# A change to a kernel

A Trainium2 kernel in raw Bass. Each change is traced through the code before it is run; then its result is given, and at the end why.

## The inputs

From the reference program:

~~~python
kernel_name = 'mk_xattn_ffn_d1_seqx_r4_2ed512'
~~~

The reference program's inputs, by name, type and shape:

~~~text
x: float32 [128, 128, 256]
ctx_1024: float32 [128, 128, 256]
L0_xattn_Wq: float32 [256, 256]
L0_xattn_Wk: float32 [256, 256]
L0_xattn_Wv: float32 [256, 256]
L0_xattn_Wo: float32 [256, 256]
L0_ffn_shared_up: float32 [2, 128, 256]
L0_ffn_shared_down: float32 [2, 256, 128]
L0_ffn_routed_up: float32 [16, 128, 256]
L0_ffn_routed_down: float32 [16, 256, 128]
L0_ffn_router_w: float32 [16, 256]
~~~

## The kernel

This version passes the check below.

~~~python
import concourse.bass as bass
from concourse import mybir
from contextlib import ExitStack
F32 = mybir.dt.float32
F32R = mybir.dt.float32r
BF16 = mybir.dt.bfloat16
F16 = mybir.dt.float16
ALU = mybir.AluOpType
ACT = mybir.ActivationFunctionType
AX = mybir.AxisListType
P = 128
B, S, E = 128, 128, 256
KC = E // P
NH, HD = 16, 16
GT = 4
G = B // GT
T = GT * P
NSH, NRT, TOPK, EH = 2, 16, 4, 128
NX = NSH + NRT
VP = HD + 1
VW = 3 * VP
NP3 = 3
HC = NH // KC
TERMS = [(0, 0), (0, 1), (0, 2), (1, 0), (1, 1), (2, 0)]
SROWS = len(TERMS) * HD
STACK_DMAS = len(TERMS) + NP3
SCALE = 1.0 / HD ** 0.5
EPS = 1e-5
ORDER = """
S0 LN1+ d d GT- TA0 u TB0 u XN+ PV0 u d OT0 u OP0
S1 d d TA1 u TB1 d u PV1 XT2_0 u XT+ d OT1 XD+ RT0 u OP1
S2 Q0+ d d TA2 u Q1+ TB2 d u PV2 XT2_1 u d CTX+ OT2 RT1 u OP2
S3 d d TA3 u TB3 d u PV3 XT2_2 u K0+ d OT3 K1+ RT2 u OP3
d V0+ XT2_3 V1+ d RT3 d FE ROUTE U0 FIN U1
""".split()
def steps():
    up, down, out = 2, 0, []
    for w in ORDER:
        if w == "u":
            out.append(("UP", up, -1))
            up += 1
        elif w == "d":
            out.append(("DN", down, -1))
            down += 1
        elif w in ("FE", "FIN"):
            out.append((w, 0, -1))
        elif w in ("U0", "U1"):
            out.append(("UP", int(w[1]), 0))
        else:
            far = {"+": 1, "-": -1}.get(w[-1], 0)
            w = w.rstrip("+-")
            name, n = (w, 0) if w in ("CTX", "GT", "LN1", "XN", "XT", "XD", "ROUTE") else (w[:-1].rstrip("_"), int(w[-1]))
            out.append((name, n, far))
    assert up == NX and down == NX
    return out
STEP = steps()
FRONT = [e for e in STEP if e[2] == 1]
PROLOGUE = [(name, n, 0) for name, n, _ in FRONT]
FIRST = [e for e in STEP if e[2] != -1]
LAST = [e for e in STEP if e[2] != 1]
DRAIN = [e for e in STEP if e[2] == -1]
QBANK = 0
BANKS_OF = {"K": lambda n: [n], "V": lambda n: [2 + n], "XT": lambda n: [0, 1], "Q": lambda n: [QBANK + n],
            "S": lambda n: [0, 1, 2, 3], "TA": lambda n: [0, 1], "TB": lambda n: [2, 3], "PV": lambda n: [0, 1],
            "OT": lambda n: [2], "OP": lambda n: [3], "XT2": lambda n: [2], "RT": lambda n: [3],
            "GT": lambda n: [2], "FIN": lambda n: [0, 1]}
def uses(stages, b):
    return [(name, n) for name, n, _ in stages if name in BANKS_OF and b in BANKS_OF[name](n)]
class Uses:
    def __init__(self, stages, before):
        self.order = [uses(stages, b) for b in range(4)]
        self.before = before
    def nth(self, b, stage, n):
        return self.before[b] + self.order[b].index((stage, n)) + 1
def fills(*lists):
    return [sum(len(uses(x, b)) for x in lists) for b in range(4)]
def program(nc, x, ctx_t, wq, wk, wv, wo, sup, sdn, rup, rdn, rw, parts_dram, out):
    es = ExitStack()
    with es:
        def sb(name, shape, dt=F32):
            return es.enter_context(nc.sbuf_tensor(name, shape, dt))
        def sem(name):
            return es.enter_context(nc.semaphore(name))
        ident = sb("ident", [P, P])
        neg_half = sb("neg_half", [P, GT])
        sel = sb("sel", [P, NRT], F32R)
        self32 = sb("self32", [P, NRT])
        wp = [sb(f"wp{k}", [P, 4, KC, E], F32R) for k in "hl"]
        wu = [sb(f"wu{k}", [P, KC, NX, EH], F32R) for k in "hl"]
        wd = [sb(f"wd{k}", [P, NX, E], F32R) for k in "hl"]
        wr = sb("wr", [P, KC, NRT])
        xin = sb("xin", [P, GT, E])
        xy = [sb(f"xy{p}", [P, GT, E]) for p in range(2)]
        cg = sb("cg", [P, KC, T])
        at = [sb(f"at{k}", [P, KC, T], F32R) for k in "hl"]
        xn = sb("xn", [P, 2, E])
        qk = sb("qk", [P, KC, GT, NP3, P], BF16)
        stack = sb("stack", [P, 2, 2, NH, P], BF16)
        rest = sb("rest", [P, 2, T])
        vp = sb("vp", [P, GT, NH, VW], BF16)
        pr = sb("pr", [P, NH, P])
        ph = sb("ph", [P, NH, P], F16)
        pl = sb("pl", [P, NH, P], F16)
        od = sb("od", [P, NH, VP])
        o = sb("o", [P, NH, HD])
        ot = [sb(f"ot{k}", [P, KC, P], F32R) for k in "hl"]
        xn2 = sb("xn2", [P, E])
        t32 = sb("t32", [P, KC, P])
        x2 = [[sb(f"x2{k}{p}", [P, KC, T], F32R) for k in "hl"] for p in range(2)]
        gt = sb("gt", [P, T], F32R)
        act = sb("act", [P, 3, T])
        hh = sb("hh", [P, 3, T], F32R)
        hl = sb("hl", [P, 3, T], F32R)
        st1, mv1, ve1, rs1 = sb("st1", [P, GT, 6]), sb("mv1", [P, GT, 2]), sb("ve1", [P, GT]), sb("rs1", [P, GT])
        st2, mv2, ve2, rs2 = sb("st2", [P, 6]), sb("mv2", [P, 2]), sb("ve2", [P, 1]), sb("rs2", [P, 1])
        mx, nm, rd = sb("mx", [P, NH]), sb("nm", [P, NH]), sb("rd", [P, NH])
        lg, lm, nlm = sb("lg", [P, GT, NRT]), sb("lm", [P, GT, 8]), sb("nlm", [P, GT])
        rsum, rrec = sb("rsum", [P, GT]), sb("rrec", [P, GT])
        prob = sb("prob", [P, GT, NRT + TOPK])
        top = sb("top", [P, GT, 8])
        struck = sb("struck", [P, GT, NRT + TOPK])
        gate = sb("gate", [P, GT, NRT])
        pad = sb("pad", [P, 1])
        gs = sb("gs", [P, GT, 2 * NRT], F32R)
        A = [es.enter_context(nc.psum_tensor(f"A{b}", [P, 512], F32)) for b in range(4)]
        U = es.enter_context(nc.psum_tensor("U", [P, 512], F32))
        W = es.enter_context(nc.psum_tensor("W", [P, 512], F32))
        FB = [es.enter_context(nc.psum_tensor(f"F{c}", [P, 512], F32)) for c in range(KC)]
        w_in = [sem(f"w_in{k}") for k in range(2)]
        router_in = sem("router_in")
        w_hi = sem("w_hi")
        w_split = sem("w_split")
        const0 = sem("const0")
        const = sem("const")
        sel_set = sem("sel_set")
        dve_const = sem("dve_const")
        pool_set = sem("pool_set")
        x_in, x_res = sem("x_in"), sem("x_res")
        ctx_in = sem("ctx_in")
        stored = sem("stored")
        fillA = [sem(f"fillA{b}") for b in range(4)]
        drainA = [sem(f"drainA{b}") for b in range(4)]
        ctx_hi, ctx_lo = sem("ctx_hi"), sem("ctx_lo")
        hi_part = [sem(f"hi_part{k}") for k in range(2)]
        mid_part = [sem(f"mid_part{k}") for k in range(2)]
        parts = [sem(f"parts{k}") for k in range(2)]
        qk_out = sem("qk_out")
        stacked = [sem(f"stacked{k}") for k in range(2)]
        ln1_st, ln1_mv, ln1_ve, ln1_rs = sem("ln1_st"), sem("ln1_mv"), sem("ln1_ve"), sem("ln1_rs")
        xn_ready, xn_used = sem("xn_ready"), sem("xn_used")
        xt_hi = sem("xt_hi")
        mx_ready, nm_ready, p_hi = sem("mx_ready"), sem("nm_ready"), sem("p_hi")
        od_ready, rd_ready, o_ready, ot_hi = sem("od_ready"), sem("rd_ready"), sem("o_ready"), sem("ot_hi")
        ln2_st, ln2_mv, ln2_ve, ln2_rs = sem("ln2_st"), sem("ln2_mv"), sem("ln2_ve"), sem("ln2_rs")
        xn2_ready, x2_hi, x2_lo = sem("xn2_ready"), sem("x2_hi"), sem("x2_lo")
        rt_step, rt_exp = sem("rt_step"), sem("rt_exp")
        gate_set = sem("gate_set")
        gates = sem("gates")
        KR = 8
        upF, gelu, bcast, gated = sem("up_filled"), sem("gelu_done"), sem("bcast_filled"), sem("w_drained")
        h_hi, h_lo, dn_done = sem("h_hi"), sem("h_lo"), sem("dn_done")
        f_evict = sem("f_evict")
        block = es.enter_context(nc.Block())
        NP = 6
        stage = [pr[:, :, :].rearrange("p a b -> p (a b)"), stack[:, 0, :, :, :].rearrange("p s h t -> p (s h t)").bitcast(F32)]
        def weight_pieces():
            c = "(c p)"
            pieces = [[((k, k * KC * E), w.rearrange(f"{c} n -> p c n", p=P), lambda t, k=k: t[:, k, :, :], (KC, E))
                       for k, w in enumerate((wq, wk, wv, wo))]]
            pieces.append([((0, 0), sup.rearrange(f"{c} s e -> p c (s e)", p=P),
                            lambda t: t[:, :, 0:NSH, :].rearrange("p c s e -> p c (s e)"), (KC, NSH * EH)),
                           ((1, KC * NSH * EH), sdn, lambda t: t[:, 0:NSH, :], (NSH, E))])
            half = NRT // 2
            for k in range(2):
                pieces.append([((0, 0), rup.rearrange(f"{c} r e -> p c r e", p=P)[:, :, k * half:(k + 1) * half, :]
                                .rearrange("p c r e -> p c (r e)"),
                                lambda t, k=k: t[:, :, NSH + k * half:NSH + (k + 1) * half, :]
                                .rearrange("p c r e -> p c (r e)"), (KC, half * EH))])
            for k in range(2):
                pieces.append([((1, 0), rdn[:, k * half:(k + 1) * half, :],
                                lambda t, k=k: t[:, NSH + k * half:NSH + (k + 1) * half, :], (half, E))])
            return pieces
        PIECES = weight_pieces()
        TARGET = [lambda m: wp, lambda m: wd if m else wu, lambda m: wu, lambda m: wu, lambda m: wd, lambda m: wd]
        def staged(n, off, shape):
            a, b = shape
            return stage[n % 2][:, off:off + a * b].rearrange("p (a b) -> p a b", a=a)
        def tiles(ap):
            return ap.rearrange("p (i t) -> p i t", i=GT)
        def wait(eng, s, v):
            if isinstance(v, int) and v <= 0:
                return
            eng.wait_ge(s, v)
        def wait_apart(s, v):
            nc.vector.wait_ge(s, v)
            nc.vector.memset(pad[:, :], 0.0)
        def wait_filled(eng, u, b, stg, n):
            eng.wait_ge(fillA[b], u.nth(b, stg, n))
        def wait_drained(eng, u, b, stg, n):
            eng.wait_ge(drainA[b], u.nth(b, stg, n))
        def wait_free(eng, u, b, stg, n):
            wait(eng, drainA[b], u.nth(b, stg, n) - 1)
        lead, each = fills(PROLOGUE, FIRST), fills(STEP)
        def before(g):
            return [a + (g - 1) * k for a, k in zip(lead, each)]
        def run_steps(eng, stage_parts):
            def walk(stages, g, p, before):
                u = Uses(stages, before)
                for name, n, far in stages:
                    if name in stage_parts:
                        stage_parts[name](g + far, (p + far) % 2, n, u)
            walk(PROLOGUE, 0, 0, [0] * 4)
            walk(FIRST, 0, 0, fills(PROLOGUE))
            walk(STEP, 1, 1, before(1))
            with eng.Fori(0, (G - 4) // 2) as i:
                walk(STEP, i * 2 + 2, 0, before(i * 2 + 2))
                walk(STEP, i * 2 + 3, 1, before(i * 2 + 3))
            walk(STEP, G - 2, 0, before(G - 2))
            walk(LAST, G - 1, 1, before(G - 1))
            walk(DRAIN, G, 0, [a + k for a, k in zip(before(G - 1), fills(LAST))])
        @block.sync
        def _(sp):
            for n in range(NP):
                if n >= 2:
                    sp.wait_ge(w_split, n - 1)
                for (_, off), src, _, shape in PIECES[n]:
                    sp.dma_start(staged(n, off, shape), src).then_inc(w_in[n % 2], 16)
            sp.dma_start(wr[:, :, :], rw.rearrange("(c p) r -> p c r", p=P)).then_inc(router_in, 16)
            def load_x(row):
                sp.dma_start(xin[:, :, :], x[bass.ds(row, GT), :, :].rearrange("b s e -> s b e")).then_inc(x_in, 16)
            def keep_x(p):
                sp.dma_start(xy[p][:, :, :], xin[:, :, :]).then_inc(x_res, 16)
            def load_ctx(token):
                sp.dma_start(cg[:, :, :], ctx_t[:, bass.ds(token, T)].rearrange("(c p) t -> p c t", p=P)).then_inc(ctx_in, 16)
            def store(f, p, u):
                for k in range(2):
                    wait_drained(sp, u, k, "FIN", 0)
                    sp.dma_start(out[bass.ds(f * GT + 2 * k, 2), :, :].rearrange("b s e -> s b e"),
                                 xy[p][:, 2 * k:2 * k + 2, :]).then_inc(stored, 16)
            def next_ctx(g):
                sp.wait_ge(ctx_lo, g)
                load_ctx(g * T)
            def next_x(g, p, normalised=False, load=True):
                if not normalised:
                    sp.wait_ge(xn_ready, g * GT)
                keep_x(p)
                if load:
                    sp.wait_ge(x_res, g * 16)
                    load_x(g * GT)
            def keep_parts(g, p, what):
                for c in range(KC):
                    sp.wait_ge(parts[c], g * 3 + what + 1)
                    sp.dma_start(parts_dram[what][p][c, :, :, :, :, :].rearrange("i q d h t -> (d h) (i q) t"),
                                 qk[:, c, :, :, :].rearrange("p i q t -> p (i q) t")).then_inc(qk_out, 16)
            def load_stack(g, p, i):
                def rows(what, parts_, at_):
                    n = len(parts_) * HD
                    src = parts_dram[what][p][:, i, parts_[0]:parts_[-1] + 1, :, :, :]
                    sp.dma_start(stack[at_ * HD:at_ * HD + n, what, i % 2, :, :].rearrange("r (c h) t -> r c (h t)", c=KC),
                                 src.rearrange("c q d h t -> (q d) c (h t)")).then_inc(stacked[i % 2], 16)
                for k, (q, _) in enumerate(TERMS):
                    rows(0, [q], k)
                k = 0
                while k < len(TERMS):
                    n = 1
                    while k + n < len(TERMS) and TERMS[k + n][1] == TERMS[k][1] + n:
                        n += 1
                    rows(1, [t[1] for t in TERMS[k:k + n]], k)
                    k += n
            def front(g, p):
                keep_parts(g, p, 0)
                keep_parts(g, p, 1)
            def first_stacks(g, p, u=None):
                sp.wait_ge(qk_out, (g + 1) * 2 * KC * 16)
                for i in range(2):
                    if u is not None and STEP.index(("S", 2 + i, 0)) > STEP.index(("K", 0, 1)):
                        wait_filled(sp, u, 3, "S", 2 + i)
                    load_stack(g, p, i)
            def last_stacks(g, p, u):
                for i in range(2):
                    wait_filled(sp, u, 3, "S", i)
                    load_stack(g, p, 2 + i)
            def step(g, p, load=True):
                u = Uses(STEP, before(g))
                last_stacks(g, p, u)
                front(g + 1, 1 - p)
                first_stacks(g + 1, 1 - p, u)
                store(g - 1, 1 - p, u)
                sp.wait_ge(stored, g * 32)
                if load:
                    next_ctx(g + 2)
                next_x(g + 2, 1 - p, normalised=True, load=load)
            load_x(0)
            load_ctx(0)
            next_x(1, 0)
            front(0, 0)
            next_ctx(1)
            first_stacks(0, 0)
            u0 = Uses(FIRST, fills(PROLOGUE))
            last_stacks(0, 0, u0)
            next_x(2, 1)
            front(1, 1)
            next_ctx(2)
            first_stacks(1, 1, u0)
            step(1, 1)
            with sp.Fori(0, (G - 4) // 2) as i:
                step(i * 2 + 2, 0)
                step(i * 2 + 3, 1)
            step(G - 2, 0, load=False)
            u1 = Uses(LAST, before(G - 1))
            last_stacks(G - 1, 1, u1)
            store(G - 2, 0, u1)
            store(G - 1, 1, Uses(DRAIN, [a + k for a, k in zip(before(G - 1), fills(LAST))]))
            sp.wait_ge(stored, 32 * G)
        @block.tensor
        def _(pe):
            mm, tr = nc.tensor.matmul, nc.tensor.transpose
            def three(dst, wh, wl, mh, ml, first=True, last=True):
                passes = [(w(c), m(c)) for c in range(KC) for w, m in ((wh, mh), (wh, ml), (wl, mh))]
                for k, (w, m) in enumerate(passes):
                    ins = mm(dst, w, m, start=first and k == 0, stop=last and k == len(passes) - 1)
                return ins
            def proj(which, c_out):
                return [lambda c, k=k: wp[k][:, which, c, c_out * P:(c_out + 1) * P] for k in range(2)]
            def K(g, p, c, u):
                if c == 0:
                    pe.wait_ge(ctx_hi, g + 1)
                    pe.wait_ge(ctx_lo, g + 1)
                wait_free(pe, u, c, "K", c)
                three(A[c][:, :], *proj(1, c), lambda k: at[0][:, k, :], lambda k: at[1][:, k, :]).then_inc(fillA[c], 1)
            def V(g, p, n, u):
                wait_free(pe, u, 2 + n, "V", n)
                for k in range(2):
                    tok = slice((2 * n + k) * P, (2 * n + k + 1) * P)
                    ins = three(A[2 + n][:, k * E:(k + 1) * E],
                                lambda c: at[0][:, c, tok], lambda c: at[1][:, c, tok],
                                lambda c: wp[0][:, 2, c, :], lambda c: wp[1][:, 2, c, :])
                ins.then_inc(fillA[2 + n], 1)
            def XT(g, p, n, u):
                wait_free(pe, u, 0, "XT", 0)
                wait_free(pe, u, 1, "XT", 0)
                for i in range(GT):
                    pe.wait_ge(xn_ready, g * GT + i + 1)
                    for c in range(KC):
                        ins = tr(A[c][:, i * P:(i + 1) * P], xn[:, i % 2, c * P:(c + 1) * P], ident[:, :])
                        if i == GT - 1:
                            ins.then_inc(fillA[c], 1)
                        if c == KC - 1 and i < GT - 1:
                            ins.then_inc(xn_used, 1)
            def Q(g, p, c, u):
                if c == 0:
                    wait_drained(pe, u, 0, "XT", 0)
                    wait_drained(pe, u, 1, "XT", 0)
                b = QBANK + c
                wait_free(pe, u, b, "Q", c)
                three(A[b][:, :], *proj(0, c), lambda k: at[0][:, k, :], lambda k: at[1][:, k, :]).then_inc(fillA[b], 1)
            def Sc(g, p, i, u):
                pe.wait_ge(stacked[i % 2], (g * 2 + i // 2 + 1) * STACK_DMAS * 16)
                for b in range(4):
                    wait_free(pe, u, b, "S", i)
                    for k in range(4):
                        ins = mm(A[b][:, k * P:(k + 1) * P], stack[0:SROWS, 0, i % 2, 4 * b + k, :],
                                 stack[0:SROWS, 1, i % 2, 4 * b + k, :], start=True, stop=True)
                    ins.then_inc(fillA[b], 1)
            def transposes(u, stg, banks, i):
                for b in banks:
                    wait_free(pe, u, b, stg, i)
                    for k in range(4):
                        ins = tr(A[b][:, k * P:(k + 1) * P], pr[:, 4 * b + k, :], ident[:, :])
                    ins.then_inc(fillA[b], 1)
            def TA(g, p, i, u):
                transposes(u, "TA", (0, 1), i)
            def TB(g, p, i, u):
                transposes(u, "TB", (2, 3), i)
            def PV(g, p, i, u):
                pe.wait_ge(parts[i // 2], g * 3 + 3)
                for b in range(2):
                    wait_free(pe, u, b, "PV", i)
                    for k in range(NH // 2):
                        j = b * (NH // 2) + k
                        if k % 4 == 0:
                            wait_drained(pe, u, j // 4, "TA" if j < 8 else "TB", i)
                        dst = A[b][:, k * VW:(k + 1) * VW]
                        mm(dst, ph[:, j, :], vp[:, i, j, :], start=True, stop=False)
                        ins = mm(dst, pl[:, j, :], vp[:, i, j, :], start=False, stop=True)
                    ins.then_inc(fillA[b], 1)
            def OT(g, p, i, u):
                pe.wait_ge(o_ready, g * GT + i + 1)
                wait_free(pe, u, 2, "OT", i)
                of = o[:, :, :].rearrange("p h d -> p (h d)")
                for c in range(KC):
                    ins = tr(A[2][:, c * P:(c + 1) * P], of[:, c * P:(c + 1) * P], ident[:, :])
                ins.then_inc(fillA[2], 1)
            def OP(g, p, i, u):
                wait_drained(pe, u, 2, "OT", i)
                wait_free(pe, u, 3, "OP", i)
                three(A[3][:, 0:E], lambda c: ot[0][:, c, :], lambda c: ot[1][:, c, :],
                      lambda c: wp[0][:, 3, c, :], lambda c: wp[1][:, 3, c, :]).then_inc(fillA[3], 1)
            def XT2(g, p, i, u):
                pe.wait_ge(xn2_ready, g * GT + i + 1)
                wait_free(pe, u, 2, "XT2", i)
                for c in range(KC):
                    ins = tr(A[2][:, c * P:(c + 1) * P], xn2[:, c * P:(c + 1) * P], ident[:, :])
                ins.then_inc(fillA[2], 1)
            def RT(g, p, i, u):
                wait_drained(pe, u, 2, "XT2", i)
                wait_free(pe, u, 3, "RT", i)
                for c in range(KC):
                    ins = mm(A[3][:, 0:NRT], t32[:, c, :], wr[:, c, :], start=c == 0, stop=c == KC - 1)
                ins.then_inc(fillA[3], 1)
            def GTr(g, p, n, u):
                pe.wait_ge(gates, g + 1)
                wait_free(pe, u, 2, "GT", 0)
                for i in range(GT):
                    ins = tr(A[2][0:2 * NRT, i * P:(i + 1) * P], gs[:, i, :].bitcast(F32), ident[:, :])
                ins.then_inc(fillA[2], 1)
            def UP(f, p, r, u):
                if r == 0:
                    pe.wait_ge(x2_lo, (f + 1) * GT)
                wait(pe, gelu, f * NX + r)
                three(U[:, :], lambda c: wu[0][:, c, r, :], lambda c: wu[1][:, c, r, :],
                      lambda c: x2[p][0][:, c, :], lambda c: x2[p][1][:, c, :]).then_inc(upF, 1)
                if r >= NSH:
                    if r == NSH:
                        wait_drained(pe, u, 2, "GT", 0)
                    wait(pe, gated, f * NRT + r - NSH)
                    e = r - NSH
                    mm(W[:, :], sel[:, e:e + 1].broadcast_to([P, P]), gt[:, :], start=True, stop=True).then_inc(bcast, 1)
            def DN(f, p, r, u):
                pe.wait_ge(h_lo, f * NX + r + 1)
                if r == 0:
                    wait(pe, f_evict, f * 2)
                for c in range(KC):
                    for k, (w, h) in enumerate(((wd[0], hh), (wd[0], hl), (wd[1], hh))):
                        ins = mm(FB[c][:, :], w[:, r, c * P:(c + 1) * P], h[:, r % 3, :],
                                 start=r == 0 and k == 0, stop=r == NX - 1 and k == 2)
                ins.then_inc(dn_done, 1)
            def FIN(f, p, n, u):
                pe.wait_ge(f_evict, f * 2 + 2)
                for b in range(2):
                    wait_free(pe, u, b, "FIN", 0)
                    for k in range(2):
                        for c in range(KC):
                            i = 2 * b + k
                            ins = tr(A[b][:, k * E + c * P:k * E + (c + 1) * P], cg[:, c, i * P:(i + 1) * P], ident[:, :])
                    ins.then_inc(fillA[b], 1)
            pe.wait_ge(const, 1)
            pe.wait_ge(dve_const, 1)
            pe.wait_ge(w_split, NP)
            pe.wait_ge(router_in, 16)
            run_steps(pe, {"K": K, "V": V, "XT": XT, "Q": Q, "S": Sc, "TA": TA, "TB": TB, "PV": PV, "OT": OT,
                           "OP": OP, "XT2": XT2, "RT": RT, "GT": GTr, "UP": UP, "DN": DN, "FIN": FIN})
        @block.scalar
        def _(act_e):
            ac = nc.scalar.activation
            def split_high(g, c, what, u, b, stg):
                wait_filled(act_e, u, b, stg, c)
                wait(act_e, qk_out, (g * 2 + what) * KC * 16)
                ac(qk[:, c, :, 0, :], tiles(A[b][:, :]), ACT.Copy).then_inc(hi_part[c], 1)
            def K(g, p, c, u):
                split_high(g, c, 1, u, c, "K")
            def V(g, p, n, u):
                b = 2 + n
                wait_filled(act_e, u, b, "V", n)
                for k in range(2):
                    ins = ac(vp[:, 2 * n + k, :, 0:HD],
                             A[b][:, k * E:(k + 1) * E].rearrange("p (h d) -> p h d", h=NH), ACT.Copy)
                ins.then_inc(hi_part[n], 1)
            def XD(g, p, n, u):
                for c in range(KC):
                    wait_filled(act_e, u, c, "XT", 0)
                    ac(at[0][:, c, :], A[c][:, :], ACT.Copy).then_inc(xt_hi, 1)
            def Q(g, p, c, u):
                split_high(g, c, 0, u, QBANK + c, "Q")
            def Sc(g, p, i, u):
                for b in range(4):
                    act_e.wait_ge(nm_ready, g * 16 + 4 * i + b + 1)
                    for k in range(4):
                        j = 4 * b + k
                        ins = ac(pr[:, j, :], A[b][:, k * P:(k + 1) * P], ACT.Exp, bias=nm[:, j:j + 1], scale=SCALE)
                    ins.then_inc(drainA[b], 1)
            def high_parts(g, u, stg, banks, i):
                for b in banks:
                    wait_filled(act_e, u, b, stg, i)
                    ac(ph[:, 4 * b:4 * b + 4, :].rearrange("p h t -> p (h t)"), A[b][:, :], ACT.Copy).then_inc(p_hi, 1)
            def TA(g, p, i, u):
                high_parts(g, u, "TA", (0, 1), i)
            def TB(g, p, i, u):
                high_parts(g, u, "TB", (2, 3), i)
            def OT(g, p, i, u):
                wait_filled(act_e, u, 2, "OT", i)
                ac(ot[0][:, :, :].rearrange("p c t -> p (c t)"), A[2][:, 0:E], ACT.Copy).then_inc(ot_hi, 1)
            def XT2(g, p, i, u):
                wait_filled(act_e, u, 2, "XT2", i)
                wait(act_e, x2_lo, g * GT + i)
                ac(t32[:, :, :].rearrange("p c t -> p (c t)"), A[2][:, 0:E], ACT.Copy).then_inc(drainA[2], 1)
            def ROUTE(g, p, n, u):
                act_e.wait_ge(rt_step, g * KR + 2)
                for i in range(GT):
                    ins = ac(gate[:, i, :], lg[:, i, :], ACT.Exp, bias=nlm[:, i:i + 1])
                ins.then_inc(rt_exp, 1)
            def GTr(g, p, n, u):
                wait_filled(act_e, u, 2, "GT", 0)
                ac(gt[0:2 * NRT, :], A[2][0:2 * NRT, :], ACT.Copy).then_inc(drainA[2], 1)
            def UP(f, p, r, u):
                act_e.wait_ge(upF, f * NX + r + 1)
                wait(act_e, h_lo, f * NX + r - 2)
                ac(act[:, r % 3, :], U[:, :], ACT.Gelu).then_inc(gelu, 1)
            def FE(f, p, n, u):
                act_e.wait_ge(dn_done, (f + 1) * NX)
                for c in range(KC):
                    ac(cg[:, c, :], FB[c][:, :], ACT.Copy).then_inc(f_evict, 1)
            act_e.wait_ge(w_split, NP)
            act_e.wait_ge(dve_const, 1)
            run_steps(act_e, {"K": K, "V": V, "XD": XD, "Q": Q, "S": Sc, "TA": TA, "TB": TB, "OT": OT, "XT2": XT2,
                              "ROUTE": ROUTE, "GT": GTr, "UP": UP, "FE": FE})
        @block.vector
        def _(dve):
            v = nc.vector
            v.memset(vp[:, :, :, :].rearrange("p t h v -> p (t h v)"), 0.0).then_inc(const0, 1)
            v.memset(gt[:, :].bitcast(F32), 0.0)
            v.memset(neg_half[:, :], -0.5)
            dve.wait_ge(const0, 1)
            for k in range(TOPK):
                v.memset(prob[:, :, NRT + k:NRT + k + 1], -1.0 - k)
            v.memset(vp[:, :, :, HD:HD + 1], 1.0)
            dve.wait_ge(sel_set, 2)
            v.tensor_copy(sel[:, :], self32[:, :]).then_inc(dve_const, 1)
            count = [0, 0]
            hi = 0
            for n in range(NP):
                count[n % 2] += 16 * len(PIECES[n])
                dve.wait_ge(w_in[n % 2], count[n % 2])
                jobs = [(staged(n, off, shape), [part(t) for t in TARGET[n](m)])
                        for (m, off), _, part, shape in PIECES[n]]
                for src, (h, _) in jobs:
                    v.tensor_copy(h, src).then_inc(w_hi, 1)
                hi += len(jobs)
                dve.wait_ge(w_hi, hi)
                for src, (h, l) in jobs:
                    ins = v.tensor_tensor(l, src, h.bitcast(F32), ALU.subtract)
                ins.then_inc(w_split, 1)
            def CTX(g, p, n, u):
                dve.wait_ge(ctx_in, (g + 1) * 16)
                wait_filled(dve, u, QBANK + 1, "Q", 1)
                v.tensor_copy(at[0][:, :, :], cg[:, :, :]).then_inc(ctx_hi, 1)
            def split_rest(g, c, what, u, b, stg):
                wait(dve, parts[c], g * 3 + what)
                dve.wait_ge(hi_part[c], g * 3 + what + 1)
                v.tensor_tensor(tiles(rest[:, c, :]), tiles(A[b][:, :]), qk[:, c, :, 0, :], ALU.subtract).then_inc(drainA[b], 1)
                wait_drained(dve, u, b, stg, c)
                v.tensor_copy(qk[:, c, :, 1, :], tiles(rest[:, c, :])).then_inc(mid_part[c], 1)
            def Q(g, p, c, u):
                split_rest(g, c, 0, u, QBANK + c, "Q")
            def K(g, p, c, u):
                split_rest(g, c, 1, u, c, "K")
            def V(g, p, n, u):
                b = 2 + n
                dve.wait_ge(parts[n], g * 3 + 2)
                dve.wait_ge(hi_part[n], g * 3 + 3)
                for k in range(2):
                    ins = v.tensor_tensor(rest[:, n, k * E:(k + 1) * E].rearrange("p (h d) -> p h d", h=NH),
                                          A[b][:, k * E:(k + 1) * E].rearrange("p (h d) -> p h d", h=NH),
                                          vp[:, 2 * n + k, :, 0:HD], ALU.subtract)
                ins.then_inc(drainA[b], 1)
                wait_drained(dve, u, b, "V", n)
                for k in range(2):
                    ins = v.tensor_copy(vp[:, 2 * n + k, :, VP:VP + HD],
                                        rest[:, n, k * E:(k + 1) * E].rearrange("p (h d) -> p h d", h=NH))
                ins.then_inc(mid_part[n], 1)
            def LN1(g, p, n, u):
                dve.wait_ge(x_in, (g + 1) * 16)
                for i in range(GT):
                    ins = v.bn_stats(st1[:, i, :], xin[:, i, :])
                ins.then_inc(ln1_st, 1)
                wait_apart(ln1_st, g + 1)
                for i in range(GT):
                    ins = v.bn_aggr(mv1[:, i, :], st1[:, i, :])
                ins.then_inc(ln1_mv, 1)
                dve.wait_ge(ln1_mv, g + 1)
                v.tensor_scalar(ve1[:, :], mv1[:, :, 1], EPS, None, ALU.add).then_inc(ln1_ve, 1)
            def normalise(g, tiles):
                for i in tiles:
                    if i < 2:
                        wait(dve, xn_used, g * (GT - 1))
                    else:
                        dve.wait_ge(xn_used, g * (GT - 1) + i - 1)
                    v.tensor_scalar(xn[:, i % 2, :], xin[:, i, :], mv1[:, i, 0:1], rs1[:, i:i + 1],
                                    ALU.subtract, ALU.mult).then_inc(xn_ready, 1)
            def XN(g, p, n, u):
                dve.wait_ge(ln1_rs, g + 1)
                normalise(g, (0, 1))
            def XT(g, p, n, u):
                normalise(g, (2, 3))
            def XD(g, p, n, u):
                for c in range(KC):
                    dve.wait_ge(xt_hi, g * KC + c + 1)
                    v.tensor_tensor(at[1][:, c, :], A[c][:, :], at[0][:, c, :].bitcast(F32), ALU.subtract)\
                        .then_inc(drainA[c], 1)
            def Sc(g, p, i, u):
                for b in range(4):
                    wait_filled(dve, u, b, "S", i)
                    v.reduce_max(mx[:, 4 * b:4 * b + 4], A[b][:, :].rearrange("p (h t) -> p h t", h=4), AX.X)\
                        .then_inc(mx_ready, 1)
                    dve.wait_ge(mx_ready, g * 16 + 4 * i + b + 1)
                    v.tensor_scalar(nm[:, 4 * b:4 * b + 4], mx[:, 4 * b:4 * b + 4], -SCALE, None, ALU.mult)\
                        .then_inc(nm_ready, 1)
            def low_parts(g, banks, i):
                for b in banks:
                    dve.wait_ge(p_hi, g * 16 + 4 * i + b + 1)
                    hs = slice(4 * b, 4 * b + 4)
                    v.tensor_tensor(pl[:, hs, :].rearrange("p h t -> p (h t)"), A[b][:, :],
                                    ph[:, hs, :].rearrange("p h t -> p (h t)"), ALU.subtract).then_inc(drainA[b], 1)
            def TA(g, p, i, u):
                low_parts(g, (0, 1), i)
            def TB(g, p, i, u):
                low_parts(g, (2, 3), i)
            def PV(g, p, i, u):
                for b in range(2):
                    wait_filled(dve, u, b, "PV", i)
                    hs = slice(b * NH // 2, (b + 1) * NH // 2)
                    v.tensor_reduce(od[:, hs, :],
                                    A[b][:, 0:NH // 2 * VW].rearrange("p (h q e) -> p h e q", h=NH // 2, q=3),
                                    AX.X, ALU.add).then_inc(drainA[b], 1)
                for b in range(2):
                    wait_drained(dve, u, b, "PV", i)
                v.reciprocal(rd[:, :], od[:, :, HD]).then_inc(rd_ready, 1)
                dve.wait_ge(rd_ready, g * GT + i + 1)
                v.tensor_tensor(o[:, :, :], od[:, :, 0:HD], rd[:, :].unsqueeze(2).broadcast_to([P, NH, HD]), ALU.mult)\
                    .then_inc(o_ready, 1)
            def OT(g, p, i, u):
                dve.wait_ge(ot_hi, g * GT + i + 1)
                v.tensor_tensor(ot[1][:, :, :].rearrange("p c t -> p (c t)"), A[2][:, 0:E],
                                ot[0][:, :, :].rearrange("p c t -> p (c t)").bitcast(F32), ALU.subtract)\
                    .then_inc(drainA[2], 1)
            def OP(g, p, i, u):
                if i == 0:
                    dve.wait_ge(x_res, (g + 1) * 16)
                wait_filled(dve, u, 3, "OP", i)
                v.tensor_tensor(xy[p][:, i, :], A[3][:, 0:E], xy[p][:, i, :], ALU.add).then_inc(drainA[3], 1)
                wait_drained(dve, u, 3, "OP", i)
                v.bn_stats(st2[:, :], xy[p][:, i, :]).then_inc(ln2_st, 1)
                wait_apart(ln2_st, g * GT + i + 1)
                v.bn_aggr(mv2[:, :], st2[:, :]).then_inc(ln2_mv, 1)
                dve.wait_ge(ln2_mv, g * GT + i + 1)
                v.tensor_scalar(ve2[:, :], mv2[:, 1:2], EPS, None, ALU.add).then_inc(ln2_ve, 1)
                dve.wait_ge(ln2_rs, g * GT + i + 1)
                v.tensor_scalar(xn2[:, :], xy[p][:, i, :], mv2[:, 0:1], rs2[:, 0:1], ALU.subtract, ALU.mult)\
                    .then_inc(xn2_ready, 1)
            def XT2(g, p, i, u):
                wait_drained(dve, u, 2, "XT2", i)
                dst = slice(i * P, (i + 1) * P)
                v.tensor_copy(x2[p][0][:, :, dst], t32[:, :, :]).then_inc(x2_hi, 1)
                dve.wait_ge(x2_hi, g * GT + i + 1)
                v.tensor_tensor(x2[p][1][:, :, dst], t32[:, :, :], x2[p][0][:, :, dst].bitcast(F32), ALU.subtract)\
                    .then_inc(x2_lo, 1)
            def RT(g, p, i, u):
                wait_filled(dve, u, 3, "RT", i)
                v.tensor_copy(lg[:, i, :], A[3][:, 0:NRT]).then_inc(drainA[3], 1)
            def ROUTE(g, p, n, u):
                done = [g * KR]
                def link(ins):
                    done[0] = done[0] + 1
                    ins.then_inc(rt_step, 1)
                    wait_apart(rt_step, done[0])
                wait_apart(drainA[3], u.nth(3, "RT", GT - 1))
                for i in range(GT):
                    ins = v.max(lm[:, i, :], lg[:, i, :])
                link(ins)
                link(v.tensor_scalar(nlm[:, :], lm[:, :, 0], -1.0, None, ALU.mult))
                dve.wait_ge(rt_exp, g + 1)
                link(v.reduce_sum(rsum[:, :], gate[:, :, :], AX.X))
                link(v.reciprocal(rrec[:, :], rsum[:, :]))
                link(v.tensor_tensor(prob[:, :, 0:NRT], gate[:, :, :],
                                     rrec[:, :].unsqueeze(2).broadcast_to([P, GT, NRT]), ALU.mult))
                for i in range(GT):
                    ins = v.max(top[:, i, :], prob[:, i, 0:NRT])
                link(ins)
                link(v.tensor_copy(top[:, :, TOPK:8], prob[:, :, NRT:NRT + TOPK]))
                for i in range(GT):
                    ins = v.match_replace(struck[:, i, :], top[:, i, :], prob[:, i, :], 0.0)
                link(ins)
                v.tensor_tensor(gate[:, :, :], prob[:, :, 0:NRT], struck[:, :, 0:NRT], ALU.subtract).then_inc(gate_set, 1)
                dve.wait_ge(gate_set, g * 2 + 1)
                v.tensor_copy(gs[:, :, 0:NRT], gate[:, :, :]).then_inc(gate_set, 1)
                dve.wait_ge(gate_set, g * 2 + 2)
                v.tensor_tensor(gs[:, :, NRT:2 * NRT], gate[:, :, :], gs[:, :, 0:NRT].bitcast(F32), ALU.subtract)\
                    .then_inc(gates, 1)
            def UP(f, p, r, u):
                s = r % 3
                dve.wait_ge(gelu, f * NX + r + 1)
                if r >= NSH:
                    dve.wait_ge(bcast, f * NRT + r - NSH + 1)
                    v.tensor_tensor(act[:, s, :], W[:, :], act[:, s, :], ALU.mult).then_inc(gated, 1)
                    dve.wait_ge(gated, f * NRT + r - NSH + 1)
                wait(dve, dn_done, f * NX + r - 2)
                v.tensor_copy(hh[:, s, :], act[:, s, :]).then_inc(h_hi, 1)
            def FIN(f, p, n, u):
                for b in range(2):
                    wait_filled(dve, u, b, "FIN", 0)
                    v.tensor_tensor(xy[p][:, 2 * b:2 * b + 2, :].rearrange("p i e -> p (i e)"), A[b][:, :],
                                    xy[p][:, 2 * b:2 * b + 2, :].rearrange("p i e -> p (i e)"), ALU.add)\
                        .then_inc(drainA[b], 1)
            run_steps(dve, {"CTX": CTX, "Q": Q, "K": K, "V": V, "LN1": LN1, "XN": XN, "XT": XT, "XD": XD, "S": Sc, "TA": TA, "TB": TB, "PV": PV, "OT": OT,
                            "OP": OP, "XT2": XT2, "RT": RT, "ROUTE": ROUTE, "UP": UP, "FIN": FIN})
        @block.gpsimd
        def _(pool):
            q = nc.gpsimd
            q.memset(ident[:, :], 0.0)
            q.memset(self32[:, :], 0.0).then_inc(pool_set, 1)
            pool.wait_ge(pool_set, 1)
            q.affine_select(out=ident[:, :], in_=ident[:, :], compare_op=ALU.not_equal, fill=1.0,
                            base=0, pattern=[[-1, P]], channel_multiplier=1).then_inc(const, 1)
            for k in range(2):
                q.affine_select(out=self32[:, :], in_=self32[:, :], compare_op=ALU.not_equal, fill=1.0,
                                base=-k * NRT, pattern=[[-1, NRT]], channel_multiplier=1).then_inc(sel_set, 1)
                pool.wait_ge(sel_set, k + 1)
            pool.wait_ge(dve_const, 1)
            def CTX(g, p, n, u):
                pool.wait_ge(ctx_hi, g + 1)
                q.tensor_tensor(at[1][:, :, :], cg[:, :, :], at[0][:, :, :].bitcast(F32), ALU.subtract).then_inc(ctx_lo, 1)
            def split_low(g, c, what):
                pool.wait_ge(mid_part[c], g * 3 + what + 1)
                q.tensor_tensor(qk[:, c, :, 2, :], tiles(rest[:, c, :]), qk[:, c, :, 1, :], ALU.subtract).then_inc(parts[c], 1)
            def Q(g, p, c, u):
                split_low(g, c, 0)
            def K(g, p, c, u):
                split_low(g, c, 1)
            def V(g, p, n, u):
                pool.wait_ge(mid_part[n], g * 3 + 3)
                for k in range(2):
                    ins = q.tensor_tensor(vp[:, 2 * n + k, :, 2 * VP:2 * VP + HD],
                                          rest[:, n, k * E:(k + 1) * E].rearrange("p (h d) -> p h d", h=NH),
                                          vp[:, 2 * n + k, :, VP:VP + HD], ALU.subtract)
                ins.then_inc(parts[n], 1)
            def LN1(g, p, n, u):
                pool.wait_ge(ln1_ve, g + 1)
                q.tensor_tensor(rs1[:, :], ve1[:, :], neg_half[:, :], ALU.pow).then_inc(ln1_rs, 1)
            def OP(g, p, i, u):
                pool.wait_ge(ln2_ve, g * GT + i + 1)
                q.tensor_tensor(rs2[:, :], ve2[:, :], neg_half[:, 0:1], ALU.pow).then_inc(ln2_rs, 1)
            def UP(f, p, r, u):
                s = r % 3
                pool.wait_ge(h_hi, f * NX + r + 1)
                q.tensor_tensor(hl[:, s, :], act[:, s, :], hh[:, s, :].bitcast(F32), ALU.subtract).then_inc(h_lo, 1)
            run_steps(pool, {"CTX": CTX, "Q": Q, "K": K, "V": V, "LN1": LN1, "OP": OP, "UP": UP})
def transposed_weights(inputs):
    import numpy as np
    def c(a):
        return np.ascontiguousarray(a)
    def heads(w):
        w = np.asarray(w).reshape(KC, HC, HD, E).transpose(0, 2, 1, 3)
        return c(w.reshape(E, E).T)
    return {
        "wq": heads(inputs["L0_xattn_Wq"]),
        "wk": heads(inputs["L0_xattn_Wk"]),
        "wv": c(np.asarray(inputs["L0_xattn_Wv"]).T),
        "wo": c(np.asarray(inputs["L0_xattn_Wo"]).T),
        "sup": c(np.asarray(inputs["L0_ffn_shared_up"]).transpose(2, 0, 1)),
        "sdn": c(np.asarray(inputs["L0_ffn_shared_down"]).transpose(2, 0, 1)),
        "rup": c(np.asarray(inputs["L0_ffn_routed_up"]).transpose(2, 0, 1)),
        "rdn": c(np.asarray(inputs["L0_ffn_routed_down"]).transpose(2, 0, 1)),
        "rw": c(np.asarray(inputs["L0_ffn_router_w"]).T),
    }
def kernel(**inputs):
    import numpy as np
    import concourse.bacc as bacc
    from concourse.bass_utils import run_bass_kernel_spmd
    nc = bacc.Bacc("TRN2", target_bir_lowering=False, num_devices=1)
    arrays = {"x": np.ascontiguousarray(inputs["x"]),
              "ctx_t": np.ascontiguousarray(np.asarray(inputs["ctx_1024"]).reshape(B * S, E).T)}
    arrays.update(transposed_weights(inputs))
    args = [nc.dram_tensor(f"in_{k}", a.shape, mybir.dt.from_np(a.dtype), kind="ExternalInput").ap()
            for k, a in arrays.items()]
    out = nc.dram_tensor("out", (B, S, E), F32, kind="ExternalOutput").ap()
    parts_dram = [[nc.dram_tensor(f"parts_{what}{p}", (KC, GT, NP3, HD, HC, P), BF16, kind="Internal").ap()
                   for p in range(2)] for what in "qk"]
    program(nc, *args, parts_dram, out)
    r = run_bass_kernel_spmd(nc, [{f"in_{k}": a for k, a in arrays.items()}], core_ids=[0])
    return r.results[0]["out"]
~~~

## The check

Each version is built for the chip and then run in the instruction-level simulator with its race detector on. The run must end, and the outputs must be finite and agree with the reference within bounds. A version can fail by a data race, a semaphore race, a deadlock, NaN or inf, wrong values, a read of memory that it has not written, or a refusal by the build. The simulator fills memory that was never written with NaN and refuses most reads of bytes that still belong to an earlier tile. The race detector takes semaphore waits and drains, with what follows from them, as order. Queue order serves between TensorE's matmuls and transposes, except in the row-tile case below; on another engine it does not order a compute instruction's write after an earlier compute instruction's read, whatever the distance. It also counts as data races, when nothing orders them, two engines on one PSUM bank and 32-partition quadrant, reads included; two matmuls from different row tiles of one tiling mode into one bank and quadrant; and two Pool instructions in which different Q7 cores both read or both write the same 16 partitions, the cores being counted from each operand's start partition. A wait on an engine's compute instruction covers its earlier compute instructions. Most reads of SBUF or PSUM bytes last written under another tensor's name are refused, padding included.

## Change 1, to the kernel above

~~~diff
--- before.py
+++ after.py
@@ -27,11 +27,10 @@
 SCALE = 1.0 / HD ** 0.5
 EPS = 1e-5
 ORDER = """
-S0 LN1+ d d GT- TA0 u TB0 u XN+ PV0 u d OT0 u OP0
-S1 d d TA1 u TB1 d u PV1 XT2_0 u XT+ d OT1 XD+ RT0 u OP1
-S2 Q0+ d d TA2 u Q1+ TB2 d u PV2 XT2_1 u d CTX+ OT2 RT1 u OP2
-S3 d d TA3 u TB3 d u PV3 XT2_2 u K0+ d OT3 K1+ RT2 u OP3
-d V0+ XT2_3 V1+ d RT3 d FE ROUTE U0 FIN U1
+S0 U1 X0 ROUTE- d d LN1+ TA0 TB0 GT- u PV0 u XN+ OT0 u d OP0 d u
+S1 u X1 d d TA1 u TB1 u PV1 d XT2_0 XT+ u d OT1 XD+ RT0 OP1 Q0+ Q1+
+S2 u X2 d d TA2 u TB2 u CTX+ PV2 d XT2_1 u d OT2 RT1 OP2 K0+ K1+
+S3 u X3 d d TA3 u TB3 u PV3 d XT2_2 u d OT3 RT2 V0+ OP3 V1+ d d XT2_3 FE RT3 FIN U0
 """.split()
 def steps():
     up, down, out = 2, 0, []
@@ -45,7 +44,7 @@
         elif w in ("FE", "FIN"):
             out.append((w, 0, -1))
         elif w in ("U0", "U1"):
-            out.append(("UP", int(w[1]), 0))
+            out.append(("UP", int(w[1]), -int(w[1])))
         else:
             far = {"+": 1, "-": -1}.get(w[-1], 0)
             w = w.rstrip("+-")
@@ -59,8 +58,8 @@
 FIRST = [e for e in STEP if e[2] != -1]
 LAST = [e for e in STEP if e[2] != 1]
 DRAIN = [e for e in STEP if e[2] == -1]
-QBANK = 0
-BANKS_OF = {"K": lambda n: [n], "V": lambda n: [2 + n], "XT": lambda n: [0, 1], "Q": lambda n: [QBANK + n],
+QBANK, VBANK = 0, 0
+BANKS_OF = {"K": lambda n: [n], "V": lambda n: [VBANK + n], "XT": lambda n: [0, 1], "Q": lambda n: [QBANK + n],
             "S": lambda n: [0, 1, 2, 3], "TA": lambda n: [0, 1], "TB": lambda n: [2, 3], "PV": lambda n: [0, 1],
             "OT": lambda n: [2], "OP": lambda n: [3], "XT2": lambda n: [2], "RT": lambda n: [3],
             "GT": lambda n: [2], "FIN": lambda n: [0, 1]}
@@ -329,13 +328,14 @@
                 wait_free(pe, u, c, "K", c)
                 three(A[c][:, :], *proj(1, c), lambda k: at[0][:, k, :], lambda k: at[1][:, k, :]).then_inc(fillA[c], 1)
             def V(g, p, n, u):
-                wait_free(pe, u, 2 + n, "V", n)
+                b = VBANK + n
+                wait_free(pe, u, b, "V", n)
                 for k in range(2):
                     tok = slice((2 * n + k) * P, (2 * n + k + 1) * P)
-                    ins = three(A[2 + n][:, k * E:(k + 1) * E],
+                    ins = three(A[b][:, k * E:(k + 1) * E],
                                 lambda c: at[0][:, c, tok], lambda c: at[1][:, c, tok],
                                 lambda c: wp[0][:, 2, c, :], lambda c: wp[1][:, 2, c, :])
-                ins.then_inc(fillA[2 + n], 1)
+                ins.then_inc(fillA[b], 1)
             def XT(g, p, n, u):
                 wait_free(pe, u, 0, "XT", 0)
                 wait_free(pe, u, 1, "XT", 0)
@@ -460,7 +460,7 @@
             def K(g, p, c, u):
                 split_high(g, c, 1, u, c, "K")
             def V(g, p, n, u):
-                b = 2 + n
+                b = VBANK + n
                 wait_filled(act_e, u, b, "V", n)
                 for k in range(2):
                     ins = ac(vp[:, 2 * n + k, :, 0:HD],
@@ -472,7 +472,7 @@
                     ac(at[0][:, c, :], A[c][:, :], ACT.Copy).then_inc(xt_hi, 1)
             def Q(g, p, c, u):
                 split_high(g, c, 0, u, QBANK + c, "Q")
-            def Sc(g, p, i, u):
+            def X(g, p, i, u):
                 for b in range(4):
                     act_e.wait_ge(nm_ready, g * 16 + 4 * i + b + 1)
                     for k in range(4):
@@ -512,7 +512,7 @@
                     ac(cg[:, c, :], FB[c][:, :], ACT.Copy).then_inc(f_evict, 1)
             act_e.wait_ge(w_split, NP)
             act_e.wait_ge(dve_const, 1)
-            run_steps(act_e, {"K": K, "V": V, "XD": XD, "Q": Q, "S": Sc, "TA": TA, "TB": TB, "OT": OT, "XT2": XT2,
+            run_steps(act_e, {"K": K, "V": V, "XD": XD, "Q": Q, "X": X, "TA": TA, "TB": TB, "OT": OT, "XT2": XT2,
                               "ROUTE": ROUTE, "GT": GTr, "UP": UP, "FE": FE})
         @block.vector
         def _(dve):
@@ -555,7 +555,7 @@
             def K(g, p, c, u):
                 split_rest(g, c, 1, u, c, "K")
             def V(g, p, n, u):
-                b = 2 + n
+                b = VBANK + n
                 dve.wait_ge(parts[n], g * 3 + 2)
                 dve.wait_ge(hi_part[n], g * 3 + 3)
                 for k in range(2):
@@ -663,7 +663,7 @@
                     done[0] = done[0] + 1
                     ins.then_inc(rt_step, 1)
                     wait_apart(rt_step, done[0])
-                wait_apart(drainA[3], u.nth(3, "RT", GT - 1))
+                wait_apart(drainA[3], u.before[3])
                 for i in range(GT):
                     ins = v.max(lm[:, i, :], lg[:, i, :])
                 link(ins)
~~~

### Trace

1. Diff, in order.
 - ORDER is rewritten: `X0..X3`, `ROUTE-` and `U1` near the front, `GT-` after `TB0`, `Q`/`K`/`V` moved, `FE` before `RT3`.
 - `U0`/`U1` parse as `("UP", n, -n)`: touches `upF`, `gelu`, `h_lo`, `dn_done`, `x2`.
 - `VBANK = 0`: V goes from banks 2,3 to 0,1 on PE, ACT and DVE, with `fillA`/`drainA` 0,1.
 - ACT's `Sc` becomes `X`: reads banks 0-3, writes `pr`, increments `drainA`.
 - ROUTE's first wait becomes `wait_apart(drainA[3], u.before[3])`.

2. Parser. "u" occurs 4 times in each row, 16 in all, so `up` runs 2 to 18 = NX. "d" occurs 4, 4, 4 and 6 times, 18 in all. Both asserts hold. `X0` gives ("X", 0, 0), which is not in BANKS_OF and adds no use. `ROUTE-` is in the name list with far -1. FIRST drops U1, ROUTE and GT; DRAIN keeps them. FRONT is LN1, XN, XT, XD, Q0, Q1, CTX, K0, K1, V0, V1, still in dependency order.

3. FFN sequence. Step g runs U1(g-1), UP 2..17 of g-1, then U0(g), so the f*NX+r counts rise one at a time. FIRST ends with UP(0,0); step 1 begins f=0, r=1; DRAIN has g=32, f=31, p=(0-1)%2=1, matching LAST's p.

4. Can the three-slot ring lock? PE order is 1, d0 d1, 2 3 4, d2 d3, 5, 6, d4 d5, 7 8, d6, 9, d7, 10, d8 d9, 11 12, d10, 13, d11, 14, d12 d13, 15 16, d14, 17, d15 d16 d17. DVE's UP(r) has `wait(dve, dn_done, f * NX + r - 2)`, that is DN(r-3). UP5 needs d2, UP9 d6, UP13 d10, UP17 d14; each stands earlier on PE. U0 needs d15 of the former f and U1 needs d16, both issued in the step before. Each DN(r) follows its UP(r). ACT's `h_lo` wait for r-2 is the Pool result of r-3, also earlier. No cycle.

5. x2 parity. U0(g) and the following UPs read x2[p] into step g+1, while step g+1 writes x2[1-p]. Step g+2's XT2_0 rewrites x2[p]; DVE by then has waited on `gelu` of UP17 for f=g, and `upF` before that covers PE's reads. Closed.

6. S and X apart. ACT now runs UP between PE's S and its own exps. DVE runs S, then UP; the only wait of DVE's S on another engine is `fillA`, which PE issues before the UP. ACT's UP waits `upF`, not DVE's later work. `X` then waits `nm_ready`, g*16+4i+b+1, from DVE's S. Overwriting `pr` is ordered: `nm_ready` follows S_i's fill, which follows TB(i-1) on PE. `nm` for i+1 is written after S(i+1)'s fill, whose `wait_free` chain goes through X_i's drain. DVE finishes each bank's maximum before ACT reads that bank.

7. Bank lists. Bank 0: S0 TA0 PV0 S1 TA1 PV1 XT Q0 S2 TA2 PV2 K0 S3 TA3 PV3 V0 FIN. Bank 2: S0 TB0 GT OT0 S1 TB1 XT2_0 OT1 S2 TB2 XT2_1 OT2 S3 TB3 XT2_2 OT3 XT2_3. Bank 3: S0 TB0 OP0 S1 TB1 RT0 OP1 S2 TB2 RT1 OP2 S3 TB3 RT2 OP3 RT3. Every TA/TB directly follows its S, so `wait_free` in `transposes` still means that X's writes of those `pr` heads are complete. Each use fills and drains its bank once.

8. V in banks 0,1. All three engines use `VBANK + n`, agreeing with BANKS_OF. PE's `wait_free` for V0 waits for PV3's drain. ACT reads after the fill, and DVE after `hi_part[n]`, g*3+3, so the engines do not share the bank. Could V's `vp` writes meet PV3's reads? V follows PV3 on PE, and ACT waits for V's fill. FIN waits V's drain.

9. ROUTE. For step g+1, `u.before[3]` counts every bank 3 use through step g; the last is RT3, by its place in ORDER. For step 1 it is `lead[3]` = 16 (four each of S, TB, OP, RT; no prologue use). Could S0's drain by ACT satisfy the value instead of RT3's? `wait_free(pe, u, 3, "S", 0)` requires exactly this count before S0 fills, so X0's increment comes afterwards. In DRAIN the list adds `fills(LAST)`, correct too. `lg` is rewritten by RT0 later on DVE, after `rt_exp` and the rt_step links. ROUTE has eight `link` calls, matching KR = 8, with g offset by far.

10. ROUTE and GT across engines. DVE runs S0, UP1, ROUTE; ACT runs UP1, X0, ROUTE, so `rt_exp` is reachable. PE reaches GT after TB0 and waits `gates`, which DVE raises before TA0. UP2 follows GT and waits its drain before reading `gt`. `gs` is rewritten a step later, after DVE's waits on PE fills that follow GT.

11. Attention front. XD writes `at`; Q reads it; CTX waits Q1's fill and `ctx_hi`; K waits `ctx_hi` and `ctx_lo`. The next XT follows V on PE, so ACT's next `at` write waits behind V's reads. FE writes `cg` after DN17, which follows PE's `ctx_lo` wait in K0, so CTX's readers have finished. The next context load waits FIN's drain through `store`.

12. SP stacks. K0 now precedes S3. `STEP.index(("S", 2 + i, 0)) > STEP.index(("K", 0, 1))` is false for S2 (i=0) and true for S3 (i=1). Slot 0's reload follows K's parts, which follow K's fill, later than S2 on PE. Slot 1 explicitly waits S3's fill, and S3's stack was loaded in `last_stacks`, so SP cannot lock. Q's parts are stored before K's high part overwrites `qk`, by `qk_out`; of the step's S fills, SP waits only S0 and S1 before that DMA.

13. Singles. `xn2`: XT2_0 before OP1, XT2_1 before OP2, XT2_2 before OP3, and XT2_3 before the next OP0. `t32`: RT(i) precedes XT2_(i+1) on PE. `ot`: OP(i) precedes OT(i+1). `o`: OT(i) precedes PV(i+1), and `o_ready` also orders DVE's reuse of `od`. XN waits `ln1_rs`; Pool's LN1 sits between UP1 and UP2, and DVE issues LN1 before UP2. No reversal appears.

14. Weighing: no deadlock, race or miscount survives. The riskiest new access is DVE's ROUTE reading `lg` one step after it was written; `wait_apart(drainA[3], u.before[3])` closes it, with RT3 the last use of bank 3. The remaining risk is some unlisted cross-engine cycle in the new order. The forecast is a pass.

Verdict before the run: it passes the check (chance of passing: 88 in 100).

### Result

The version passed the check.

## Why change 1 passed

A near version deadlocked:

~~~text
DeadlockException: Deadlock detected!
simulate(): machine quiescent with 76 timeline(s) still parked — deadlock:
  core 0 I-10198: parked on SemWait { wait: SyncWait { sync_type: semaphore, id: 162, ant_name: Some("h_hi"), wait_mode: sem_ge_imm, wait_value: Some(2), wait_reg: None }, receive_overhead_ns: 35 }
  core 0 I-113: parked on SemWait { wait: SyncWait { sync_type: semaphore, id: 117, ant_name: Some("fillA3"), wait_mode: sem_ge_imm, wait_value: Some(4), wait_reg: None }, receive_overhead_ns: 0 }
[cut]
~~~

From that version to this one:

~~~diff
--- before.py
+++ after.py
@@ -45,5 +45,5 @@
             out.append((w, 0, -1))
         elif w in ("U0", "U1"):
-            out.append(("UP", int(w[1]), 0))
+            out.append(("UP", int(w[1]), -int(w[1])))
         else:
             far = {"+": 1, "-": -1}.get(w[-1], 0)
~~~

The new ORDER puts `U1` right after `S0`, while `U0` stays at the end. The easiest break is the FFN index that `U1` carries. PE's UP runs `wait(pe, gelu, f * NX + r)`, and one gelu is counted per UP, so UP(f,1) needs UP(f,0) earlier in the walk. `out.append(("UP", int(w[1]), -int(w[1])))` gives `U1` far -1 and leaves `U0` at 0. `FIRST = [e for e in STEP if e[2] != -1]` then drops `U1`. FIRST ends with UP(0,0), the first UP of step 1 is UP(0,1), and DRAIN still runs UP(31,1).

The near version gave `U1` far 0. FIRST then asked for UP(0,1) just after S0, with PE needing gelu 1 before it had issued any UP, since UP(0,0) stood behind it on PE. The message fits. The wait on `h_hi` for 2 is likely Pool's `pool.wait_ge(h_hi, f * NX + r + 1)` with f=0, r=1. The wait on `fillA3` for 4 is likely SP's `last_stacks` awaiting S1, bank 3's fourth fill after S0, TB0 and OP0, which a PE stopped after S0 cannot supply. The rule comes from the code's own wait counts; the message names no PE wait in what is printed.

The trace in hindsight. The forecast was right. Step 3 decided it: UP counts rise one at a time, with "FIRST ends with UP(0,0); step 1 begins f=0, r=1". Step 4 is false in "both issued in the step before": UP(f,0) stands at the end of step f, and d15 of f-1 is issued earlier in that same step; only d16, which UP(f,1) needs in step f+1, lies a step back. The closure stands. Step 14 named ROUTE's read of `lg` as the riskiest access, while the near run shows that `U1`'s far value was a line on which the run depended. The simulator pass settles its doubt about an unlisted cycle for the simulator; the chip is not run.

To carry over. When a software-pipelined schedule moves an entry to the front of the step, check that its iteration offset moved too, by running the first walk and comparing each counted wait (here `gelu` at f=0, r=1) with the increments issued before it.
